# A change to a kernel

A Trainium2 kernel in Tile. Each change is traced through the code before it is run; then its result is given, and at the end why.

## The inputs

The reference program's inputs, by name, type and shape:

~~~text
x: float32 [4, 512, 128, 64]
L0_conv_ln_attn_g: float32 [8192]
L0_conv_ln_attn_b: float32 [8192]
L0_conv_ln_freq_g: float32 [8192]
L0_conv_ln_freq_b: float32 [8192]
L0_conv_ln_time_g: float32 [8192]
L0_conv_ln_time_b: float32 [8192]
L0_conv_Wk: float32 [8192, 64]
L0_conv_Wv: float32 [8192, 64]
L0_conv_Wr: float32 [8192, 64]
L0_conv_Wo: float32 [64, 8192]
L0_conv_w_decay: float32 [64]
L0_conv_freq_W: float32 [64, 64, 3]
L0_conv_freq_b: float32 [64]
L0_conv_time_W: float32 [8192, 1, 3]
L0_conv_time_b: float32 [8192]
L0_conv_time_ln_g: float32 [8192]
L0_conv_time_ln_b: float32 [8192]
L0_conv_ffn_W1: float32 [64, 256]
L0_conv_ffn_b1: float32 [256]
L0_conv_ffn_W2: float32 [256, 64]
L0_conv_ffn_b2: float32 [64]
L1_conv_w_real: float32 [64, 128, 128]
L1_conv_w_imag: float32 [64, 128, 128]
~~~

## The kernel

This version passes the check below.

~~~python
from contextlib import ExitStack
import numpy as np
import concourse.bass as bass
import concourse.tile as tile
from concourse import mybir
from concourse.masks import make_identity
from concourse._compat import with_exitstack
F32 = mybir.dt.float32
AF = mybir.ActivationFunctionType
ALU = mybir.AluOpType
PSUM = bass.MemoryType.PSUM
DRAM = bass.MemoryType.DRAM
P = 128
T = 512
NF = 128
H = 64
D = NF * H
NCH = D // P
SL = 512
NS = D // SL
NPR = NCH // 2
NT = T // P
S = 64
FF = 4 * H
M = 128
KMA = 25
HALO = KMA // 2
MODES = np.concatenate([np.arange(0, M, 2), np.arange(1, M, 2)])
EPS = 1e-5
G1, B1, G2, B2, G3, B3, TB, G4, B4, W0, W1, W2 = range(12)
@with_exitstack
def conv_seq_kernel(
    ctx: ExitStack,
    tc: tile.TileContext,
    x: bass.AP,
    xt: bass.AP,
    vecs: bass.AP,
    wkvr: bass.AP,
    wo: bass.AP,
    wdec: bass.AP,
    wconv: bass.AP,
    fbias: bass.AP,
    w1: bass.AP,
    fb1: bass.AP,
    w2: bass.AP,
    fb2: bass.AP,
    wri: bass.AP,
    dft: bass.AP,
    dfte: bass.AP,
    idft: bass.AP,
    avg: bass.AP,
    avgh: bass.AP,
    out: bass.AP,
):
    B = x.shape[0]
    dram = ctx.enter_context(tc.tile_pool(name="dram", bufs=1, space=DRAM))
    x4 = [dram.tile([T, D], F32, tag=f"x4_{b}", name=f"x4_{b}") for b in range(B)]
    layer0(tc, dram, x, xt, vecs, wkvr, wo, wdec, wconv, fbias, w1, fb1, w2, fb2, x4)
    layer1(tc, x4, wri, dft, dfte, idft, avg, avgh, out)
@with_exitstack
def layer0(ctx, tc, dram, x, xt, vecs, wkvr, wo, wdec, wconv, fbias, w1, fb1, w2, fb2, x4):
    nc = tc.nc
    B = x.shape[0]
    x2d = [dram.tile([NCH, P, T], F32, tag=f"x2_{b}", name=f"x2_{b}") for b in range(B)]
    tod = [dram.tile([NCH, P, T], F32, tag=f"to_{b}", name=f"to_{b}") for b in range(B)]
    cgd = dram.tile([NCH, P], F32, tag="cgd", name="cgd")
    const = ctx.enter_context(tc.tile_pool(name="const", bufs=1))
    fr = ctx.enter_context(tc.tile_pool(name="fr", bufs=3))
    bk = ctx.enter_context(tc.tile_pool(name="bk", bufs=2))
    rowp = ctx.enter_context(tc.tile_pool(name="rowp", bufs=1))
    tiny = ctx.enter_context(tc.tile_pool(name="tiny", bufs=2))
    ps_a = ctx.enter_context(tc.tile_pool(name="ps_a", bufs=1, space=PSUM))
    ps_c = ctx.enter_context(tc.tile_pool(name="ps_c", bufs=1, space=PSUM))
    ps_s = ctx.enter_context(tc.tile_pool(name="ps_s", bufs=1, space=PSUM))
    ps_m = ctx.enter_context(tc.tile_pool(name="ps_m", bufs=1, space=PSUM))
    ps_p = ctx.enter_context(tc.tile_pool(name="ps_p", bufs=1, space=PSUM))
    def two(pool, tag):
        return pool.tile([P, 2, SL], F32, tag=tag, name=tag)
    ident = const.tile([P, P], F32, name="ident")
    make_identity(nc, ident)
    mhalf = const.tile([P, NT], F32, name="mhalf")
    nc.gpsimd.memset(mhalf, -0.5)
    ones = const.tile([P, 32], F32, name="ones")
    nc.gpsimd.memset(ones, 1.0)
    pick = const.tile([P, 2], F32, name="pick")
    nc.gpsimd.memset(pick, 0.0)
    for q in range(4):
        nc.gpsimd.memset(pick[32 * q : 32 * q + 1, q % 2 : q % 2 + 1], 1.0 / D)
    onesd = const.tile([P, 1], F32, name="onesd")
    nc.gpsimd.memset(onesd, 1.0 / D)
    def load(name, src):
        t = const.tile(list(src.shape), F32, name=name)
        nc.scalar.dma_start(t, src)
        return t
    vec = load("vec", vecs)
    wc_sb = load("wc_sb", wconv)
    dec = load("dec", wdec)
    fb_sb = load("fb_sb", fbias)
    w1_sb = load("w1_sb", w1)
    fb1_sb = load("fb1_sb", fb1)
    w2_sb = load("w2_sb", w2)
    fb2_sb = load("fb2_sb", fb2)
    sel = const.tile([P, 2, 2, S], F32, name="sel")
    for k in range(2):
        for i in range(2):
            nc.vector.tensor_copy(sel[:, k, i, :], ident[:, k * S : (k + 1) * S])
    nc.scalar.activation(dec, dec, AF.Exp)
    nc.scalar.activation(dec, dec, AF.Exp, scale=-1.0)
    decb = const.tile([P, T], F32, name="decb")
    nc.vector.tensor_copy(decb, dec.to_broadcast([P, T]))
    cb = const.tile([P, NCH], F32, name="cb")
    cgr = const.tile([P, NCH // 4, P], F32, name="cgr")
    tb_all = const.tile([P, NCH], F32, name="tb_all")
    fix = const.tile([P, NCH, 2], F32, name="fix")
    def prepare():
        cg = tiny.tile([P, NCH], F32, tag="t0", name="cg", bufs=1)
        pc = two(ps_c, "c")
        for k, v in ((0, B2), (1, G2)):
            o = pc[:, k, :]
            nc.tensor.matmul(o[:, 0:NCH], lhsT=wc_sb[:, 0:P], rhs=vec[:, v, :], start=True, stop=True)
            nc.tensor.matmul(
                o[0:H, 1:NCH], lhsT=wc_sb[H:P, P:], rhs=vec[H:P, v, 0 : NCH - 1], start=False, stop=True,
                skip_group_check=True,
            )
            nc.tensor.matmul(
                o[H:P, 0 : NCH - 1], lhsT=wc_sb[0:H, P:], rhs=vec[0:H, v, 1:NCH], start=False, stop=True,
                skip_group_check=True,
            )
        nc.vector.tensor_scalar(cb, pc[:, 0, 0:NCH], fb_sb, None, ALU.add)
        nc.vector.tensor_scalar_mul(cg, pc[:, 1, 0:NCH], -1.0)
        pg = two(ps_c, "c")
        nc.tensor.transpose(pg[0:NCH, 0, 0:P], cg, ident)
        cgt = tiny.tile([NCH, P], F32, tag="cgt", name="cgt", bufs=1)
        nc.vector.tensor_copy(cgt, pg[0:NCH, 0, 0:P])
        nc.scalar.dma_start(cgd, cgt)
        cg4 = cgd.rearrange("(i q) p -> q i p", q=4)
        for q in range(4):
            nc.scalar.dma_start(cgr[32 * q : 32 * q + 1, :, :], cg4[q : q + 1])
        t0 = tiny.tile([P, NCH], F32, tag="t0", name="t0", bufs=1)
        t1 = tiny.tile([P, NCH], F32, tag="t1", name="t1", bufs=1)
        nc.vector.tensor_tensor(t0, vec[:, W0, :], vec[:, B3, :], ALU.mult)
        nc.vector.tensor_tensor(t1, vec[:, W1, :], vec[:, B3, :], ALU.mult)
        nc.vector.tensor_tensor(t1, t1, t0, ALU.add)
        nc.vector.tensor_scalar_mul(fix[:, :, 0], t1, -1.0)
        nc.vector.tensor_scalar_mul(fix[:, :, 1], t0, -1.0)
        nc.vector.tensor_tensor(tb_all, vec[:, W2, :], vec[:, B3, :], ALU.mult)
        nc.vector.tensor_tensor(tb_all, tb_all, t1, ALU.add)
        nc.vector.tensor_tensor(tb_all, tb_all, vec[:, TB, :], ALU.add)
        for k in (W0, W1, W2):
            nc.vector.tensor_tensor(vec[:, k, :], vec[:, k, :], vec[:, G3, :], ALU.mult)
    sums = {}
    def rsqrt(rs, var):
        nc.gpsimd.tensor_scalar(rs, var, EPS, None, ALU.add)
        nc.gpsimd.tensor_tensor(rs, rs, mhalf, ALU.pow)
    def cols(name):
        return tiny.tile([P, NT], F32, tag=name, name=name)
    def spread(ps, col):
        for t in range(NT):
            nc.tensor.matmul(
                ps[:, t * P : (t + 1) * P], lhsT=col[:, t : t + 1].to_broadcast([P, P]), rhs=ident,
                start=True, stop=True,
            )
    def add_up(st, i, pair, squares, first, last):
        for j in range(2):
            for k, src in ((0, pair), (1, squares)):
                q = 2 * j + k
                nc.tensor.matmul(
                    st[32 * q : 32 * q + 32, :], lhsT=ones, rhs=src[:, j, :],
                    start=first, stop=last,
                )
    def finish(st, bank, tag):
        s_sb = rowp.tile([P, SL], F32, tag="s", name="s_sb")
        nc.scalar.copy(s_sb, st)
        yield CHAIN
        pm = bank()
        for t in range(NT):
            nc.tensor.matmul(
                pm[:, 2 * t : 2 * t + 2], lhsT=s_sb[:, t * P : (t + 1) * P], rhs=pick,
                start=True, stop=True,
            )
        me = tiny.tile([P, NT, 2], F32, tag=f"me{tag}", name="me")
        nc.vector.tensor_copy(me.rearrange("p t k -> p (t k)"), pm[:, 0 : 2 * NT])
        return me[:, :, 0], me[:, :, 1]
    def moments(mean, square, tag):
        var, rs, mrs = cols(f"var{tag}"), cols(f"rs{tag}"), cols(f"mrs{tag}")
        nc.vector.tensor_tensor(var, mean, mean, ALU.mult)
        nc.vector.tensor_tensor(var, square, var, ALU.subtract)
        rsqrt(rs, var)
        nc.vector.tensor_tensor(mrs, mean, rs, ALU.mult)
        return rs, mrs
    def rows(bank, a, b, names):
        both = rowp.tile([P, 2, SL], F32, tag=names, name=names)
        for k, col in enumerate((a, b)):
            pb = bank()
            spread(pb, col)
            nc.scalar.copy(both[:, k, :], pb)
            yield CHAIN
        return both[:, 0, :], both[:, 1, :]
    def pair_of(row):
        return row.unsqueeze(1).to_broadcast([P, 2, SL])
    def load_x(b, i):
        xp = fr.tile([P, 2, SL], F32, tag="xp", name="xp")
        nc.sync.dma_start(xp, xt[b, 2 * i : 2 * i + 2].rearrange("c p t -> p c t"))
        return xp
    def c_bank():
        return two(ps_c, "c")
    def of_a():
        return two(ps_a, "a")[:, 0, :]
    def of_p():
        return ps_p.tile([P, SL], F32, tag="p", name="p")
    projected = {}
    scanned = {}
    carried = {}
    causal = {}
    scale = {}
    opened = {}
    begin = {}
    free_s = [True]
    held = [False]
    def project(b):
        pa = two(ps_m, "m") if b == 1 else two(ps_a, "a")
        held[0] = b == 1
        if b == 0:
            psum_w = two(ps_m, "m")
            psum_q = ps_p.tile([P, SL], F32, tag="p", name="psum_q")
            st = ps_s.tile([P, SL], F32, tag="s", name="st")
        else:
            stt = rowp.tile([P, NT, NS, 6], F32, tag="stt", name="stt")
        waiting = None
        for i in range(NPR):
            first, last = i == 0, i == NPR - 1
            if b == 0:
                wq = two(fr, "x1")[:, :, 0 : 4 * S + 1]
            else:
                both = fr.tile([P, 2, 4 * S + SL], F32, tag="wx", name="both", bufs=2)
                wq, xk = both[:, :, 0 : 4 * S], both[:, :, 4 * S :]
            nc.sync.dma_start(wq[:, :, 0 : 4 * S], wkvr[2 * i : 2 * i + 2].rearrange("c p s -> p c s"))
            xp = load_x(b, i)
            if b == 0:
                nc.gpsimd.memset(wq[:, :, 4 * S :], 1.0)
                for j in range(2):
                    c = 2 * i + j
                    at = dict(start=c == 0, stop=c == NCH - 1)
                    w = wq[:, j, :]
                    nc.tensor.matmul(psum_w[:, 0, 0:2], lhsT=w[:, 0:P], rhs=vec[:, G1 : B1 + 1, c], **at)
                    nc.tensor.matmul(psum_w[0:S, 1, 0:2], lhsT=w[:, P : P + S], rhs=vec[:, G1 : B1 + 1, c], **at)
                    nc.tensor.matmul(psum_q[S:P, 0 : S + 1], lhsT=w[:, P + S : P + 2 * S], rhs=w[:, P + S :], **at)
                sq1 = bk.tile([P, 2, SL], F32, tag="sq", name="sq1")
                nc.scalar.activation(sq1, xp, AF.Square)
                if waiting is not None:
                    add_up(st, *waiting, i == 1, False)
                waiting = i, xp, sq1
            else:
                s, h = i // 2, i % 2 * 2
                nc.sync.dma_start(
                    xk, x[b, h * P : (h + 2) * P, s * SL : (s + 1) * SL].rearrange("(t p) d -> p t d", p=P)
                )
                for t in range(2):
                    nc.vector.bn_stats(stt[:, h + t, s, :], xk[:, t, :])
            for j in range(2):
                w = wq[:, j, 0 : 3 * S]
                nc.vector.tensor_scalar_mul(w, w, vec[:, G1, 2 * i + j : 2 * i + j + 1])
            for j in range(2):
                for k in range(2):
                    nc.tensor.matmul(
                        pa[:, k, :], lhsT=wq[:, j, k * P : (k + 1) * P], rhs=xp[:, j, :],
                        start=first and j == 0, stop=last and j == 1,
                    )
                yield 1.0
        if b == 0:
            add_up(st, *waiting, False, True)
        kvrg = rowp.tile([P, 2, SL], F32, tag="kvrg", name="kvrg")
        nc.scalar.copy(kvrg, pa)
        held[0] = False
        if b == 0:
            projected[b] = kvrg, st, psum_w, psum_q
        else:
            projected[b] = kvrg, stt
    def scan(b):
        kvrg, *left = projected.pop(b)
        bank = of_p if b == 1 else of_a
        rs, sq = cols("rs1"), cols("sq1")
        mean = cols("mean1")
        var = cols("var1")
        if b == 0:
            st, psum_w, psum_q = left
            m1, s1 = yield from finish(st, bank, 1)
            nc.vector.tensor_copy(mean, m1)
            nc.vector.tensor_copy(sq, s1)
            nc.vector.tensor_tensor(var, mean, mean, ALU.mult)
            nc.vector.tensor_tensor(var, sq, var, ALU.subtract)
        else:
            stt, = left
            mv = tiny.tile([P, NT, 2], F32, tag="mv", name="mv")
            for t in range(NT):
                nc.vector.bn_aggr(mv[:, t, :], stt[:, t, :, :])
            nc.vector.tensor_copy(mean, mv[:, :, 0])
            nc.vector.tensor_tensor(sq, mean, mean, ALU.mult)
            nc.vector.tensor_tensor(sq, sq, mv[:, :, 1], ALU.add)
            nc.vector.tensor_copy(var, mv[:, :, 1])
        rsqrt(rs, var)
        if b == 0:
            w_sb = const.tile([P, 2, 2], F32, name="w_sb")
            nc.vector.tensor_copy(w_sb[:, 0, :], psum_w[:, 0, 0:2])
            nc.vector.tensor_copy(w_sb[0:S, 1, :], psum_w[0:S, 1, 0:2])
            pw = bank()
            for q, (k, n) in enumerate(((0, P), (1, P), (0, S))):
                nc.tensor.matmul(
                    pw[:, 2 * q : 2 * q + 2], lhsT=sel[0:n, k, :, :].rearrange("p i s -> p (i s)"),
                    rhs=w_sb[0:n, q // 2, :], start=True, stop=True,
                )
            gw = sums["gw"] = const.tile([P, 3], F32, name="gw")
            bw = sums["bw"] = const.tile([P, 3], F32, name="bw")
            pw3 = pw[:, 0:6].rearrange("p (q k) -> p q k", k=2)
            nc.vector.tensor_scalar_mul(gw, pw3[:, :, 0], -1.0)
            nc.vector.tensor_copy(bw, pw3[:, :, 1])
            qo = sums["qo"] = const.tile([P, S + 1], F32, name="qo")
            nc.vector.tensor_copy(qo[S:P, 0:S], psum_q[S:P, 0:S])
            nc.vector.tensor_scalar_mul(qo[S:P, S:], psum_q[S:P, S : S + 1], 1.0 / D)
        gw, bw, qo = sums["gw"], sums["bw"], sums["qo"]
        rb, mb = yield from rows(bank, rs, mean, "rm3")
        if b == 0:
            kv = two(fr, "x1")
        else:
            kv = fr.tile([P, 2, 4 * S + SL], F32, tag="wx", name="kv", bufs=2)[:, :, 0:SL]
        for k in range(2):
            pk = bank()
            nc.tensor.matmul(
                pk, lhsT=sel[:, k, :, :].rearrange("p i s -> p (i s)"), rhs=kvrg[:, 0, :],
                start=True, stop=True,
            )
            nc.vector.scalar_tensor_tensor(kv[:, k, :], mb, gw[:, k : k + 1], pk, ALU.mult, ALU.add)
            nc.vector.tensor_tensor(kv[:, k, :], kv[:, k, :], rb, ALU.mult)
            yield CHAIN
        pr = bank()
        nc.tensor.matmul(
            pr, lhsT=sel[0:S, 0, :, :].rearrange("p i s -> p (i s)"), rhs=kvrg[0:S, 1, :],
            start=True, stop=True,
        )
        rg = rowp.tile([P, SL], F32, tag="rg", name="rg")
        nc.vector.scalar_tensor_tensor(rg, mb, gw[:, 2:3], pr, ALU.mult, ALU.add)
        nc.vector.tensor_tensor(rg, rg, rb, ALU.mult)
        nc.scalar.activation(rg, rg, AF.Sigmoid, bias=bw[:, 2:3])
        nc.vector.tensor_scalar(kv[:, 1, :], kv[:, 1, :], bw[:, 1:2], None, ALU.add)
        nc.vector.scalar_tensor_tensor(kv[:, 0, :], kv[:, 0, :], bw[:, 0:1], kv[:, 1, :], ALU.add, ALU.mult)
        state = rowp.tile([P, SL], F32, tag="state", name="state")
        nc.vector.tensor_tensor_scan(state, decb, kv[:, 0, :], 0.0, ALU.mult, ALU.add)
        rst = rowp.tile([P, SL], F32, tag="rst", name="rst", bufs=2)
        nc.vector.tensor_tensor(rst, rg, state, ALU.mult)
        yield CHAIN
        pq = bank()
        nc.tensor.matmul(pq[S:P, :], lhsT=qo[S:P, 0:S], rhs=rst[S:P, :], start=True, stop=True)
        hs = rowp.tile([P, SL], F32, tag="rg", name="hs")
        nc.vector.scalar_tensor_tensor(hs[S:P, :], kvrg[S:P, 1, :], 2.0, pq[S:P, :], ALU.mult, ALU.add)
        nc.vector.tensor_tensor(hs[S:P, :], hs[S:P, :], rst[S:P, :], ALU.mult)
        yield CHAIN
        pe = bank()
        for t in range(NT):
            tt = slice(t * P, (t + 1) * P)
            nc.tensor.matmul(pe[:, t : t + 1], lhsT=rst[S:P, tt], rhs=qo[S:P, S:], start=True, stop=True)
            nc.tensor.matmul(pe[:, NT + t : NT + t + 1], lhsT=hs[S:P, tt], rhs=onesd[S:P, :], start=True, stop=True)
        mean2 = cols("mean2")
        nc.vector.tensor_tensor(mean2, pe[:, 0:NT], mean, ALU.add)
        nc.vector.tensor_tensor(sq, pe[:, NT : 2 * NT], sq, ALU.add)
        rs, mrs = moments(mean2, sq, 2)
        scanned[b] = rst, rs, mrs
        yield CHAIN
    def attend_and_convolve(b):
        rst, rs, mrs = scanned.pop(b)
        rb, mb = yield from rows(of_a, rs, mrs, "rm")
        st = ps_s.tile([P, SL], F32, tag="s", name="st")
        free_s[0] = False
        x1s, zs, waiting = {}, {}, {}
        def attend(i):
            xp = load_x(b, i)
            wo_sb = fr.tile([P, P], F32, tag="wo", name="wo_sb")
            nc.sync.dma_start(wo_sb, wo[:, i, :])
            at = two(ps_a, "a")
            for j in range(2):
                js = slice(j * S, (j + 1) * S)
                nc.tensor.matmul(at[:, j, :], lhsT=wo_sb[js, :], rhs=rst[js, :], start=True, stop=True)
            x1 = x1s[i] = fr.tile([P, 2, SL], F32, tag="x1", name="x1")
            nc.vector.tensor_tensor(x1, at, xp, ALU.add)
            z = zs[i] = fr.tile([P, 2, SL], F32, tag="z", name="z", bufs=4)
            for j in range(2):
                c = 2 * i + j
                nc.vector.scalar_tensor_tensor(z[:, j, :], x1[:, j, :], vec[:, G2, c : c + 1], rb, ALU.mult, ALU.mult)
        def convolve(i):
            z = zs[i]
            cv = c_bank() if i % 2 or held[0] else two(ps_m, "m")
            for j in range(2):
                q = (2 * i + j) % 4 * 32
                nc.tensor.matmul(
                    cv[:, j, :], lhsT=cgr[q : q + 1, i // 2, :], rhs=mb[q : q + 1, :], start=True, stop=False
                )
            for j in range(2):
                if 2 * i + j > 0:
                    prev = z[:, 0, :] if j else zs[i - 1][:, 1, :]
                    nc.tensor.matmul(cv[0:H, j, :], lhsT=wc_sb[H:P, P:], rhs=prev[H:P, :], start=False,
                                     stop=False)
                if 2 * i + j < NCH - 1:
                    after = zs[i + 1][:, 0, :] if j else z[:, 1, :]
                    nc.tensor.matmul(cv[H:P, j, :], lhsT=wc_sb[0:H, P:], rhs=after[0:H, :], start=False,
                                     stop=False)
            for j in range(2):
                nc.tensor.matmul(cv[:, j, :], lhsT=wc_sb[:, 0:P], rhs=z[:, j, :], start=False, stop=True)
            for j in range(2):
                c = 2 * i + j
                nc.scalar.activation(cv[:, j, :], cv[:, j, :], AF.Gelu_apprx_tanh, bias=cb[:, c : c + 1])
            x2 = two(bk, "x2")
            nc.vector.tensor_tensor(x2, cv, x1s.pop(i), ALU.add)
            nc.gpsimd.dma_start(x2d[b][2 * i : 2 * i + 2].rearrange("c p t -> p c t"), x2)
            sq2 = bk.tile([P, 2, SL], F32, tag="sq", name="sq2")
            nc.scalar.activation(sq2, x2, AF.Square)
            zs.pop(i - 1, None)
            waiting[i] = x2, sq2
        for i in range(NPR + 3):
            if i < NPR:
                attend(i)
                yield 1.0
            if 1 < i < NPR + 2:
                convolve(i - 2)
                yield 5.0
            if i > 2:
                add_up(st, i - 3, *waiting.pop(i - 3), i == 3, i == NPR + 2)
                yield 1.0
        begin[attend_and_convolve], free_s[0] = b + 1, True
        mean3, sq3 = yield from finish(st, of_a, 3)
        carried[b] = moments(mean3, sq3, 3)
    def spare(tag, n):
        return fr.tile([P, 2, n], F32, tag=tag, name=tag, bufs={"z": 4, "wx": 2}.get(tag, 3))
    def fetch(tag, src, b, i):
        t = bk.tile([P, 2, SL + 2], F32, tag=tag, name=tag, bufs=3 if tag == "kx" else 2)[:, :, 0:SL]
        nc.sync.dma_start(t, src[b][2 * i : 2 * i + 2].rearrange("c p t -> p c t"))
        return t
    def convolve_time(b):
        bank = of_a if b == B - 1 else of_p
        rb, mb = yield from rows(bank, *carried.pop(b), "rm" if b == B - 1 else "rm3")
        st = bank()
        waiting = {}
        for i in range(NPR + 2):
            if i > 1:
                add_up(st, i - 2, *waiting.pop(i - 2), i == 2, i == NPR + 1)
            if i < NPR:
                if b == B - 1:
                    x2, xr, to = spare("xp", SL), spare("x1", SL), spare("z", SL)
                    xh = spare("wx", 4 * S + SL)[:, :, 0 : SL + 2]
                    sq = two(bk, "sq")
                    nc.sync.dma_start(x2, x2d[b][2 * i : 2 * i + 2].rearrange("c p t -> p c t"))
                else:
                    x2, xr, to = fetch("kx", x2d, b, i), two(bk, "kd"), bk.tile([P, 2, SL], F32, tag="k3", name="to", bufs=3)
                    xh = bk.tile([P, 2, SL + 2], F32, tag="kh", name="xh")
                    sq = bk.tile([P, 2, SL], F32, tag="sq4", name="sq4", bufs=2)
                nc.vector.tensor_tensor(xr, x2, pair_of(rb), ALU.mult)
                nc.gpsimd.memset(xh[:, :, 0:2], 0.0)
                nc.vector.tensor_tensor(xh[:, :, 2:], xr, pair_of(mb), ALU.subtract)
                for j in range(2):
                    c = slice(2 * i + j, 2 * i + j + 1)
                    nc.scalar.activation(
                        to[:, j, :], xh[:, j, 2:], AF.Identity, bias=tb_all[:, c], scale=vec[:, W2, c]
                    )
                    for k, w in ((1, W1), (0, W0)):
                        nc.vector.scalar_tensor_tensor(
                            to[:, j, :], xh[:, j, k : SL + k], vec[:, w, c], to[:, j, :], ALU.mult, ALU.add
                        )
                cc = slice(2 * i, 2 * i + 2)
                nc.gpsimd.tensor_tensor(to[:, :, 0:2], to[:, :, 0:2], fix[:, cc, :], ALU.add)
                nc.gpsimd.dma_start(tod[b][cc].rearrange("c p t -> p c t"), to)
                nc.scalar.activation(sq, to, AF.Square)
                waiting[i] = to, sq
            yield 7.0
        mean, sq = yield from finish(st, bank, 4)
        causal[b] = moments(mean, sq, 4)
    def residual(b, i):
        rb, mb = scale[b]
        x2 = fetch("kx", x2d, b, i)
        to = fetch("kh", tod, b, i)
        d = two(bk, "kd")
        nc.vector.tensor_tensor(d, to, pair_of(rb), ALU.mult)
        nc.vector.tensor_tensor(d, d, pair_of(mb), ALU.subtract)
        x3 = spare("z", SL) if b == B - 1 and i == 0 else bk.tile([P, 2, SL], F32, tag="k3", name="x3", bufs=3)
        for j in range(2):
            c = slice(2 * i + j, 2 * i + j + 1)
            nc.scalar.activation(d[:, j, :], d[:, j, :], AF.Identity, bias=vec[:, B4, c], scale=vec[:, G4, c])
        nc.vector.tensor_tensor(x3, d, x2, ALU.add)
        return x3
    def open_feed(b):
        last = b == B - 1
        scale[b] = yield from rows(of_a if last else of_p, *causal.pop(b), "rm3" if last else "rm4")
        opened[b] = residual(b, 0)
        yield CHAIN
    def feed_forward(b):
        x3s = {0: opened.pop(b)}
        mids, x4s, obs = {}, {}, {}
        def widen(c, m):
            x3 = x3s[c // 2][:, c % 2, :]
            pm = c_bank() if m else two(ps_m, "m")
            for h in range(2):
                hs = slice(h * H, (h + 1) * H)
                nc.tensor.matmul(
                    pm[:, h, :], lhsT=w1_sb[hs, m * P : (m + 1) * P], rhs=x3[hs, :], start=True, stop=True
                )
            mid = mids[c, m] = bk.tile([P, 2, SL], F32, tag="mid", name="mid", bufs=4)
            nc.scalar.activation(mid, pm, AF.Gelu_apprx_tanh, bias=fb1_sb[:, m : m + 1])
        def narrow(c):
            pa = ps_p.tile([P, SL], F32, tag="p", name="pa")
            for m in range(2):
                mid = mids.pop((c, m))
                for h in range(2):
                    nc.tensor.matmul(
                        pa[h * H : (h + 1) * H, :], lhsT=w2_sb[:, m, :], rhs=mid[:, h, :],
                        start=(m == 0), stop=(m == 1),
                    )
            x4t = x4s[c] = bk.tile([P, SL], F32, tag="x4t", name="x4t", bufs=3)
            nc.vector.scalar_tensor_tensor(x4t, pa, fb2_sb, x3s[c // 2][:, c % 2, :], ALU.add, ALU.add)
            if c % 2:
                x3s.pop(c // 2)
        def store(c):
            x4t = x4s.pop(c)
            pool, tag = (ps_s, "s") if free_s[0] else (ps_p, "p")
            pt = pool.tile([P, NT, P], F32, tag=tag, name="pt")
            for t in range(NT):
                nc.tensor.transpose(pt[:, t, :], x4t[:, t * P : (t + 1) * P], ident)
            s = c // 4
            if c % 4 == 0:
                obs[s] = bk.tile([P, NT, SL], F32, tag="ob", name="ob")
            nc.scalar.copy(obs[s][:, :, c % 4 * P : (c % 4 + 1) * P], pt)
            if c % 4 == 3:
                nc.gpsimd.dma_start(
                    x4[b][:, s * SL : (s + 1) * SL].rearrange("(t p) d -> p t d", p=P), obs.pop(s)
                )
        for c in range(NCH + 2):
            if c < NCH:
                widen(c, 0)
                widen(c, 1)
            if c % 2 == 0 and c // 2 + 1 < NPR:
                x3s[c // 2 + 1] = residual(b, c // 2 + 1)
            yield 2.0
            if 0 < c <= NCH:
                narrow(c - 1)
            if c > 1:
                store(c - 2)
            yield 2.5
    CHAIN = 6.0
    def run(b, stages):
        for stage, share in stages:
            for weight in stage(b):
                yield weight * share / whole[stage]
    def in_turn(leads, *pairs):
        at, running = [0.0, 0.0], [None, None]
        def step(k):
            n = int(at[k])
            b, *stages = pairs[n][k]
            if running[k] is None:
                first = stages[0][0]
                if first in needed and b not in needed[first] or begin.get(first, b) < b:
                    return False
                running[k] = run(b, stages)
            share = next(running[k], None)
            if share is None:
                running[k] = None
                at[k] = n + 1.0
            else:
                at[k] = min(at[k] + share, n + 0.999)
            return True
        while min(at) < len(pairs):
            n = int(at[0])
            lead = leads[n] + (leads[n + 1] - leads[n]) * (at[0] - n) if n < len(pairs) else 0.0
            k = 1 if at[1] < at[0] + lead else 0
            if at[k] >= len(pairs) or not step(k):
                step(1 - k)
    def nothing(b):
        yield 1.0
    J, Z, A, C, O, F = project, scan, attend_and_convolve, convolve_time, open_feed, feed_forward
    begin[A] = 0
    needed = {A: scanned, C: carried, O: causal, F: opened}
    whole = {
        J: 2.0 * NPR, Z: 7 * CHAIN, A: 7.0 * NPR + 3 * CHAIN, C: 7.0 * (NPR + 2) + 3 * CHAIN, O: 3 * CHAIN,
        F: 4.5 * (NCH + 2), nothing: 1.0,
    }
    with tc.manual_schedule(engines={nc.tensor.engine}):
        for _ in project(0):
            pass
        prepare()
        in_turn(
            (0.12, 0.12, 0.08, 0.04, 0.08, 0.02, -0.05, 0.08, 0.0),
            ((0, (Z, 0.12), (A, 0.88)), (1, (J, 0.88), (Z, 0.12))),
            ((0, (C, 1.0)), (1, (A, 1.0))),
            ((0, (O, 0.05), (F, 0.95)), (2, (J, 0.88), (Z, 0.12))),
            ((1, (C, 1.0)), (2, (A, 1.0))),
            ((1, (O, 0.05), (F, 0.95)), (3, (J, 0.88), (Z, 0.12))),
            ((2, (C, 1.0)), (3, (A, 1.0))),
            ((2, (O, 0.05), (F, 0.95)), (3, (C, 0.95), (O, 0.05))),
            ((3, (F, 1.0)), (3, (nothing, 1.0))),
        )
@with_exitstack
def layer1(ctx, tc, x4, wri, dft, dfte, idft, avg, avgh, out):
    nc = tc.nc
    B = len(x4)
    CG = 4
    G = 2
    const = ctx.enter_context(tc.tile_pool(name="const1", bufs=1))
    spec = ctx.enter_context(tc.tile_pool(name="spec", bufs=1))
    io = ctx.enter_context(tc.tile_pool(name="io", bufs=2))
    ps = ctx.enter_context(tc.tile_pool(name="ps", bufs=4, space=PSUM))
    def load(name, src):
        t = const.tile(list(src.shape), F32, name=name)
        nc.scalar.dma_start(t, src)
        return t
    dft_sb = load("dft_sb", dft)
    dfte_sb = load("dfte_sb", dfte)
    idft_sb = load("idft_sb", idft)
    avg_sb = load("avg_sb", avg)
    avgh_sb = load("avgh_sb", avgh)
    def bank(tag):
        return ps.tile([P, SL], F32, tag=tag, name=tag)
    def by_c(row):
        return row.rearrange("p (a c l) -> p a l c", c=H, l=2)
    def by_n(row):
        return row.rearrange("p (a l c) -> p a l c", c=H, l=2)
    def evacuate(i, dst, src):
        if i % 2:
            nc.scalar.copy(dst, src)
        else:
            nc.vector.tensor_copy(dst, src)
    def slab(b, s):
        xin = io.tile([P, NT, SL], F32, tag="xin", name="xin", bufs=3)
        nc.sync.dma_start(
            xin, x4[b][:, s * SL : (s + 1) * SL].rearrange("(c p) d -> p c d", p=P)
        )
        return xin
    def transform(b, xf):
        for s in range(NS):
            c = slice(s * SL, (s + 1) * SL)
            xin = slab(b, s)
            edge = io.tile([H, SL], F32, tag="edge", name="edge")
            for r in range(2):
                nc.gpsimd.dma_start(edge[32 * r : 32 * r + HALO, :], x4[b][0:HALO, c])
                nc.gpsimd.dma_start(edge[32 * r + HALO : 32 * r + 2 * HALO, :], x4[b][T - HALO : T, c])
            uv = []
            for op in (ALU.add, ALU.subtract):
                t = io.tile([P, 2, SL], F32, tag=f"uv{len(uv)}", name="uv")
                nc.vector.tensor_tensor(t, xin[:, 0:2, :], xin[:, 2:4, :], op)
                uv.append(t)
            pf = [bank("a"), bank("a")]
            for r in range(2):
                at = slice(32 * r, 32 * r + 2 * HALO)
                for h in range(2):
                    hs = slice(h * H, (h + 1) * H)
                    nc.tensor.matmul(pf[r][hs, :], lhsT=dfte_sb[at, hs], rhs=edge[at, :], start=True, stop=False)
            for r in range(2):
                for i in range(2):
                    for h in range(2):
                        nc.tensor.matmul(
                            pf[r][h * H : (h + 1) * H, :], lhsT=dft_sb[:, h, i, r, :], rhs=uv[h][:, i, :],
                            start=False, stop=(i == 1),
                        )
            for r in range(2):
                nc.scalar.copy(by_c(xf[:, r, c]), by_n(pf[r]))
    def mix(xf):
        xc = xf.rearrange("p b r (a c l) -> p b r a c l", c=H, l=2)
        for g in range(H // CG):
            w = io.tile([P, CG, 3, M], F32, tag="w", name="w")
            nc.sync.dma_start(w[:, :, 0:2, :], wri[:, g * CG : (g + 1) * CG, :, :])
            nc.gpsimd.tensor_scalar(w[:, :, 2, :], w[:, :, 1, :], -1.0, 0.0, ALU.mult, ALU.add)
            for q in range(CG // 2):
                c0 = g * CG + 2 * q
                py = [bank("b"), bank("b")]
                for r in range(2):
                    for j in range(2):
                        o = py[r][:, j * G * NF : (j + 1) * G * NF]
                        nc.tensor.matmul(
                            o, lhsT=w[:, 2 * q + j, r, :], rhs=xc[:, :, 0, :, c0 + j, :], start=True,
                            stop=False,
                        )
                        nc.tensor.matmul(
                            o, lhsT=w[:, 2 * q + j, 2 if r == 0 else 0, :], rhs=xc[:, :, 1, :, c0 + j, :],
                            start=False, stop=True,
                        )
                for r in range(2):
                    for b in range(G):
                        evacuate(
                            b,
                            xc[:, b, r, :, c0 : c0 + 2, :],
                            py[r].rearrange("p (c b a l) -> p b a c l", c=2, b=G, l=2)[:, b],
                        )
    def invert(b, xf):
        halves = {}
        def waves(s):
            c = slice(s * SL, (s + 1) * SL)
            out = []
            for i in range(2):
                eo = [bank("a"), bank("a")]
                for r in range(2):
                    for h in range(2):
                        hs = slice(h * H, (h + 1) * H)
                        nc.tensor.matmul(
                            eo[h], lhsT=idft_sb[hs, r, i, :], rhs=xf[hs, r, c],
                            start=(r == 0), stop=(r == 1),
                        )
                even = io.tile([P, SL], F32, tag="even", name="even")
                nc.scalar.copy(even, eo[0])
                pm = io.tile([P, 2, SL], F32, tag=f"uv{i}", name="pm")
                for k, op in enumerate((ALU.add, ALU.subtract)):
                    nc.vector.tensor_tensor(pm[:, k, :], even, eo[1], op)
                out.append(pm)
            halves[s] = out
        def trends(s):
            c = slice(s * SL, (s + 1) * SL)
            xin = slab(b, s)
            halo = io.tile([P, SL], F32, tag="halo", name="halo")
            for j in range(NT):
                at = 32 * j
                if j > 0:
                    nc.sync.dma_start(halo[at : at + HALO, :], x4[b][j * P - HALO : j * P, c])
                    at += HALO
                if j + 1 < NT:
                    nc.sync.dma_start(halo[at : at + HALO, :], x4[b][(j + 1) * P : (j + 1) * P + HALO, c])
            po = [bank("b") for _ in range(NT)]
            for j in range(NT):
                nc.tensor.matmul(po[j], lhsT=avg_sb[:, j, :], rhs=xin[:, j, :], start=True, stop=False)
            for j in range(NT):
                at = slice(32 * j, 32 * j + (HALO if j in (0, NT - 1) else 2 * HALO))
                nc.tensor.matmul(po[j], lhsT=avgh_sb[at, :], rhs=halo[at, :], start=False, stop=True)
            pm = halves.pop(s)
            for j in range(NT):
                nc.vector.tensor_tensor(by_n(xin[:, j, :]), by_n(po[j]), by_c(pm[j % 2][:, j // 2, :]), ALU.add)
            nc.scalar.dma_start(out[b, :, c].rearrange("(c p) d -> p c d", p=P), xin)
        for s in range(NS + 1):
            if s < NS:
                waves(s)
            if s > 0:
                trends(s - 1)
    with tc.manual_schedule(engines={nc.tensor.engine}):
        for b0 in range(0, B, G):
            xf = spec.tile([P, G, 2, D], F32, tag="xf", name="xf")
            for b in range(G):
                transform(b0 + b, xf[:, b, :, :])
            mix(xf)
            for b in range(G):
                invert(b0 + b, xf[:, b, :, :])
def _constants():
    a = np.zeros((T, T))
    for t in range(T):
        for s in range(t - HALO, t + KMA - HALO):
            a[t, min(max(s, 0), T - 1)] += 1.0 / KMA
    around = np.zeros((T, T))
    for t in range(T):
        for s in range(t - HALO, t + KMA - HALO):
            around[t, s % T] += 1.0 / KMA
    k, n = MODES, np.arange(T)
    angle = 2.0 * np.pi * ((k[:, None] * n[None, :]) % T) / T
    waves = np.stack([np.cos(angle), -np.sin(angle)])
    dft = waves @ (np.eye(T) - around)
    dft = np.stack([dft[:, :H, : T // 2], dft[:, H:, : T // 2]])
    at = np.concatenate([np.arange(HALO), np.arange(T - HALO, T)])
    edge = (waves @ (around - a))[:, :, at]
    dfte = np.zeros((2, 32, M))
    dfte[:, : 2 * HALO] = edge.transpose(0, 2, 1)
    weight = np.where(k == 0, 1.0, 2.0)[:, None] / T
    idft = waves * weight
    idft[1, k == 0] = 0.0
    tiles = [slice(i * P, (i + 1) * P) for i in range(NT)]
    avg = np.stack([a[s, s].T for s in tiles], axis=1)
    avgh = np.zeros((NT, 32, P))
    for j, s in enumerate(tiles):
        at = [t for t in range(s.start - HALO, s.start) if t >= 0]
        at += [t for t in range(s.stop, s.stop + HALO) if t < T]
        avgh[j, : len(at)] = a[s][:, at].T
    c = {
        "dft": dft.transpose(3, 0, 1, 2).reshape(2, P, 2, 2, H).transpose(1, 2, 0, 3, 4),
        "dfte": dfte.reshape(2 * 32, M),
        "idft": idft[:, :, : T // 2].reshape(2, M, 2, P).transpose(1, 0, 2, 3),
        "avg": avg,
        "avgh": avgh.reshape(P, P),
    }
    return {n: v.astype(np.float32) for n, v in c.items()}
def _inputs(x, i):
    def cols(v):
        return v.reshape(NCH, P).T
    time_w = i["time_W"].reshape(D, 3)
    vecs = [i[n] for n in ("ln_attn_g", "ln_attn_b", "ln_freq_g", "ln_freq_b", "ln_time_g")]
    vecs += [i[n] for n in ("ln_time_b", "time_b", "time_ln_g", "time_ln_b")]
    vecs += [time_w[:, k] for k in range(3)]
    wkvr = np.concatenate([i["Wk"], i["Wv"], i["Wr"], i["Wo"].T], axis=1)
    wo = i["Wo"].reshape(S, NPR, 2, P).transpose(2, 0, 1, 3)
    taps = i["freq_W"].transpose(2, 1, 0)
    wconv = np.zeros((P, 3 * H), np.float32)
    for a in range(2):
        for b in range(2):
            wconv[a * H : (a + 1) * H, b * H : (b + 1) * H] = taps[a - b + 1]
    wconv[H:, 2 * H :] = taps[0]
    wconv[:H, 2 * H :] = taps[2]
    b = x.shape[0]
    a = {
        "x": x.reshape(b, T, D),
        "xt": x.reshape(b, T, D).transpose(0, 2, 1).reshape(b, NCH, P, T),
        "vecs": np.stack([cols(v) for v in vecs], axis=1),
        "wkvr": wkvr.reshape(NCH, P, 4 * S),
        "wo": wo.reshape(P, NPR, P),
        "wdec": np.concatenate([i["w_decay"]] * 2)[:, None],
        "wconv": wconv,
        "fbias": np.concatenate([i["freq_b"]] * 2)[:, None],
        "w1": np.concatenate([i["ffn_W1"]] * 2, axis=0),
        "fb1": i["ffn_b1"].reshape(2, P).T,
        "w2": i["ffn_W2"].reshape(2, P, H).transpose(1, 0, 2),
        "fb2": np.concatenate([i["ffn_b2"]] * 2)[:, None],
        "wri": np.stack([i["w_real"], i["w_imag"]], axis=2)[:, MODES][..., MODES].transpose(1, 0, 2, 3),
        **_constants(),
    }
    return {n: np.ascontiguousarray(v) for n, v in a.items()}
def kernel(**inputs):
    import concourse.bacc as _bacc
    from concourse.bass_utils import run_bass_kernel_spmd as _run
    given = {n.split("_conv_", 1)[-1]: np.asarray(v) for n, v in inputs.items()}
    x = given.pop("x")
    arrays = _inputs(x, given)
    nc = _bacc.Bacc("TRN2", target_bir_lowering=False, num_devices=1)
    args = [nc.dram_tensor(f"in_{n}", v.shape, F32, kind="ExternalInput").ap() for n, v in arrays.items()]
    args.append(nc.dram_tensor("out_0", (x.shape[0], T, D), F32, kind="ExternalOutput").ap())
    with tile.TileContext(nc) as tc:
        conv_seq_kernel(tc, *args)
    r = _run(nc, [{f"in_{n}": v for n, v in arrays.items()}], core_ids=[0])
    return r.results[0]["out_0"].reshape(x.shape)
~~~

## The check

Each version is built for the chip and then run in the instruction-level simulator with its race detector on. The run must end, and the outputs must be finite and agree with the reference within bounds. A version can fail by a data race, a semaphore race, a deadlock, NaN or inf, wrong values, a read of memory that it has not written, or a refusal by the build. The simulator fills memory that was never written with NaN and refuses most reads of bytes that still belong to an earlier tile. Tile gives a tile its slot at its first write; tiles of one tag take their slots in the order in which the code first writes them, while other ready work may be reordered; a deadlock over slots is found when the kernel is built.

## Change 1, to the kernel above

~~~diff
--- before.py
+++ after.py
@@ -63,7 +63,7 @@
     B = x.shape[0]
     x2d = [dram.tile([NCH, P, T], F32, tag=f"x2_{b}", name=f"x2_{b}") for b in range(B)]
     tod = [dram.tile([NCH, P, T], F32, tag=f"to_{b}", name=f"to_{b}") for b in range(B)]
-    cgd = dram.tile([NCH, P], F32, tag="cgd", name="cgd")
+    cgd = dram.tile([NCH, 2, P], F32, tag="cgd", name="cgd")
     const = ctx.enter_context(tc.tile_pool(name="const", bufs=1))
     fr = ctx.enter_context(tc.tile_pool(name="fr", bufs=3))
     bk = ctx.enter_context(tc.tile_pool(name="bk", bufs=2))
@@ -108,14 +108,18 @@
     nc.scalar.activation(dec, dec, AF.Exp, scale=-1.0)
     decb = const.tile([P, T], F32, name="decb")
     nc.vector.tensor_copy(decb, dec.to_broadcast([P, T]))
-    cb = const.tile([P, NCH], F32, name="cb")
-    cgr = const.tile([P, NCH // 4, P], F32, name="cgr")
+    ends = [const.tile([P, 8, H], F32, name=f"ends{k}") for k in range(2)]
+    for t in ends:
+        nc.gpsimd.memset(t, 0.0)
+    at_one = const.tile([P, 2], F32, name="at_one")
+    nc.vector.tensor_tensor(at_one[:, 0:1], ident[:, 1:2], ident[:, H + 1 : H + 2], ALU.add)
+    nc.vector.tensor_scalar(at_one[:, 1:2], at_one[:, 0:1], -1.0, 1.0, ALU.mult, ALU.add)
     tb_all = const.tile([P, NCH], F32, name="tb_all")
     fix = const.tile([P, NCH, 2], F32, name="fix")
     def prepare():
-        cg = tiny.tile([P, NCH], F32, tag="t0", name="cg", bufs=1)
+        both = tiny.tile([P, 2, NCH], F32, tag="t0", name="both", bufs=1)
         pc = two(ps_c, "c")
-        for k, v in ((0, B2), (1, G2)):
+        for k, v in ((0, G2), (1, B2)):
             o = pc[:, k, :]
             nc.tensor.matmul(o[:, 0:NCH], lhsT=wc_sb[:, 0:P], rhs=vec[:, v, :], start=True, stop=True)
             nc.tensor.matmul(
@@ -126,18 +130,16 @@
                 o[H:P, 0 : NCH - 1], lhsT=wc_sb[0:H, P:], rhs=vec[0:H, v, 1:NCH], start=False, stop=True,
                 skip_group_check=True,
             )
-        nc.vector.tensor_scalar(cb, pc[:, 0, 0:NCH], fb_sb, None, ALU.add)
-        nc.vector.tensor_scalar_mul(cg, pc[:, 1, 0:NCH], -1.0)
+        nc.vector.tensor_scalar_mul(both[:, 0, :], pc[:, 0, 0:NCH], -1.0)
+        nc.vector.tensor_scalar(both[:, 1, :], pc[:, 1, 0:NCH], fb_sb, None, ALU.add)
         pg = two(ps_c, "c")
-        nc.tensor.transpose(pg[0:NCH, 0, 0:P], cg, ident)
-        cgt = tiny.tile([NCH, P], F32, tag="cgt", name="cgt", bufs=1)
-        nc.vector.tensor_copy(cgt, pg[0:NCH, 0, 0:P])
-        nc.scalar.dma_start(cgd, cgt)
-        cg4 = cgd.rearrange("(i q) p -> q i p", q=4)
-        for q in range(4):
-            nc.scalar.dma_start(cgr[32 * q : 32 * q + 1, :, :], cg4[q : q + 1])
-        t0 = tiny.tile([P, NCH], F32, tag="t0", name="t0", bufs=1)
-        t1 = tiny.tile([P, NCH], F32, tag="t1", name="t1", bufs=1)
+        nc.tensor.transpose(pg[:, 0, 0:P], both.rearrange("p k c -> p (k c)"), ident)
+        cgt = tiny.tile([P, P], F32, tag="cgt", name="cgt", bufs=1)
+        nc.vector.tensor_copy(cgt, pg[:, 0, 0:P])
+        for k in range(2):
+            nc.scalar.dma_start(cgd[:, k, :], cgt[k * NCH : (k + 1) * NCH, :])
+        t01 = tiny.tile([P, 2, NCH], F32, tag="t0", name="t01", bufs=1)
+        t0, t1 = t01[:, 0, :], t01[:, 1, :]
         nc.vector.tensor_tensor(t0, vec[:, W0, :], vec[:, B3, :], ALU.mult)
         nc.vector.tensor_tensor(t1, vec[:, W1, :], vec[:, B3, :], ALU.mult)
         nc.vector.tensor_tensor(t1, t1, t0, ALU.add)
@@ -368,51 +370,65 @@
     def attend_and_convolve(b):
         rst, rs, mrs = scanned.pop(b)
         rb, mb = yield from rows(of_a, rs, mrs, "rm")
+        nc.vector.tensor_scalar(mb, mb, at_one[:, 1:2], at_one[:, 0:1], ALU.mult, ALU.add)
         st = ps_s.tile([P, SL], F32, tag="s", name="st")
         free_s[0] = False
-        x1s, zs, waiting = {}, {}, {}
+        x1s, zs, ws, waiting = {}, {}, {}, {}
         def attend(i):
             xp = load_x(b, i)
             wo_sb = fr.tile([P, P], F32, tag="wo", name="wo_sb")
             nc.sync.dma_start(wo_sb, wo[:, i, :])
+            if i % 4 == 0:
+                for h in range(2):
+                    nc.sync.dma_start(
+                        ends[i // 4 % 2][h * H : h * H + 2, :, :],
+                        cgd[2 * i : 2 * i + 8, :, h * H : (h + 1) * H].rearrange("c k h -> k c h"),
+                    )
             at = two(ps_a, "a")
             for j in range(2):
                 js = slice(j * S, (j + 1) * S)
                 nc.tensor.matmul(at[:, j, :], lhsT=wo_sb[js, :], rhs=rst[js, :], start=True, stop=True)
+            wcs = fr.tile([P, 2, P + H], F32, tag="wcs", name="wcs", bufs=4)
+            for j in range(2):
+                c = 2 * i + j
+                ws[c] = wcs[:, j, :]
+                nc.scalar.mul(wcs[:, j, :], wc_sb, vec[:, G2, c : c + 1])
             x1 = x1s[i] = fr.tile([P, 2, SL], F32, tag="x1", name="x1")
             nc.vector.tensor_tensor(x1, at, xp, ALU.add)
-            z = zs[i] = fr.tile([P, 2, SL], F32, tag="z", name="z", bufs=4)
+            z = fr.tile([P, 2, SL], F32, tag="z", name="z", bufs=4)
+            for j in range(2):
+                zs[2 * i + j] = z[:, j, :]
+            nc.vector.tensor_tensor(z, x1, pair_of(rb), ALU.mult)
+        def convolve(i):
+            cv = c_bank() if i % 2 or held[0] else two(ps_m, "m")
+            for j in range(2):
+                c, o = 2 * i + j, 2 * i + 1 - j
+                if c > 0:
+                    nc.tensor.matmul(
+                        cv[0:H, j, :], lhsT=ws[c - 1][H:P, P:], rhs=zs[c - 1][H:P, :], start=j == 0, stop=False
+                    )
+                if c < NCH - 1:
+                    nc.tensor.matmul(
+                        cv[H:P, j, :], lhsT=ws[c + 1][0:H, P:], rhs=zs[c + 1][0:H, :], start=j == 0, stop=False
+                    )
+                for h in range(2):
+                    hs = slice(h * H, (h + 1) * H)
+                    nc.tensor.matmul(
+                        cv[hs, 1 - j, :], lhsT=ends[i // 4 % 2][hs, o % 8, :], rhs=mb[hs, :],
+                        start=j == 0 or (o == 0 and h == 0), stop=False,
+                    )
             for j in range(2):
                 c = 2 * i + j
-                nc.vector.scalar_tensor_tensor(z[:, j, :], x1[:, j, :], vec[:, G2, c : c + 1], rb, ALU.mult, ALU.mult)
-        def convolve(i):
-            z = zs[i]
-            cv = c_bank() if i % 2 or held[0] else two(ps_m, "m")
-            for j in range(2):
-                q = (2 * i + j) % 4 * 32
-                nc.tensor.matmul(
-                    cv[:, j, :], lhsT=cgr[q : q + 1, i // 2, :], rhs=mb[q : q + 1, :], start=True, stop=False
-                )
-            for j in range(2):
-                if 2 * i + j > 0:
-                    prev = z[:, 0, :] if j else zs[i - 1][:, 1, :]
-                    nc.tensor.matmul(cv[0:H, j, :], lhsT=wc_sb[H:P, P:], rhs=prev[H:P, :], start=False,
-                                     stop=False)
-                if 2 * i + j < NCH - 1:
-                    after = zs[i + 1][:, 0, :] if j else z[:, 1, :]
-                    nc.tensor.matmul(cv[H:P, j, :], lhsT=wc_sb[0:H, P:], rhs=after[0:H, :], start=False,
-                                     stop=False)
-            for j in range(2):
-                nc.tensor.matmul(cv[:, j, :], lhsT=wc_sb[:, 0:P], rhs=z[:, j, :], start=False, stop=True)
-            for j in range(2):
-                c = 2 * i + j
-                nc.scalar.activation(cv[:, j, :], cv[:, j, :], AF.Gelu_apprx_tanh, bias=cb[:, c : c + 1])
+                nc.tensor.matmul(cv[:, j, :], lhsT=ws[c][:, 0:P], rhs=zs[c], start=False, stop=True)
+            nc.scalar.activation(cv, cv, AF.Gelu_apprx_tanh)
             x2 = two(bk, "x2")
             nc.vector.tensor_tensor(x2, cv, x1s.pop(i), ALU.add)
             nc.gpsimd.dma_start(x2d[b][2 * i : 2 * i + 2].rearrange("c p t -> p c t"), x2)
             sq2 = bk.tile([P, 2, SL], F32, tag="sq", name="sq2")
             nc.scalar.activation(sq2, x2, AF.Square)
-            zs.pop(i - 1, None)
+            for c in (2 * i - 2, 2 * i - 1):
+                zs.pop(c, None)
+                ws.pop(c, None)
             waiting[i] = x2, sq2
         for i in range(NPR + 3):
             if i < NPR:
~~~

### Trace

**1. The hunks.**
- H1: DRAM `cgd` becomes [64, 2, 128].
- H2: `cb` and `cgr` go. New are `ends[0..1]` [128, 8, 64] (GpSimd memset to 0) and `at_one` [128, 2]. `both` [128, 2, 64] takes tag "t0", and the PSUM halves of `pc` swap.
- H3: `both` is filled and transposed into `pg[:, 0, 0:P]`. `cgt` is [128, 128]. Two DMAs write `cgd`. `t01` replaces `t0` and `t1`.
- H4: `mb` is rewritten in place. DMAs load `ends` when `i % 4 == 0`. New tag "wcs" [128, 2, 192], bufs 4. `z = x1*rb`. `convolve` gets new matmuls and start flags, one Gelu without bias, and new pops.

**2. `prepare`.** `both[:,0]` = −conv(G2) and `both[:,1]` = conv(B2)+fbias. After the transpose, `cgt` rows 0–63 hold cg and rows 64–127 hold cb, so `cgd[c,0,:]` = cg and `cgd[c,1,:]` = cb. All 128 rows are written. Tag "t0" has bufs 1: `both` is last read by the transpose, which does not depend on `t01`, so the slot is released without a cycle.

**3. `at_one` and `mb`.** Column 0 is 1 on partitions 1 and 65, and column 1 is 1 minus that. `mb*at_one[:,1] + at_one[:,0]` makes rows 1 and 65 equal 1 and keeps mrs elsewhere. `ident` is written before it is read. `rb` is the other half of the tile and is untouched. In A, `mb` is read only by the `ends` matmuls.

**4. Algebra.** `ends[..][hH + k, c', :]` = `cgd[2i + c', k, hH:(h+1)H]`. Against `mb[hs]`, row 0 gives cg·mrs, row 1 gives cb·1, and rows 2–63 are zero times finite values. Scaling the rows of `wc_sb` by `G2[:, c]` equals scaling z of chunk c. The neighbour terms use `ws[c-1]` with `zs[c-1]` and `ws[c+1]` with `zs[c+1]`, which matches. For pair i the group base is 8·(i//4). At i=5, o=11 gives 11%8=3, which is chunk 8+3.

**5. Is `ends` overwritten while still needed?** Loop trip i traces `attend(i)` and then `convolve(i-2)`.
- `attend(4)` loads `ends[1]`, while convolve(2) and (3) read `ends[0]`.
- `attend(8)` reloads `ends[0]`. Its last reader, convolve(3), was traced at trip 5, and convolve(6) and (7) read `ends[1]`.
- `attend(28)` loads `ends[1]` with `cgd[56:64]`, which is in bounds.
- The next batch's A is held by `begin.get(first, b) < b` until `begin[A] = b + 1`, set after the loop.

The indexing holds.

**6. Slots and dictionaries.** `convolve(i)` reads chunks 2i−1 to 2i+2, that is pairs i−1, i and i+1, with pair i+2 already traced. Four "wcs" tiles are live against bufs 4, the same count as "z". `attend(i+3)` reuses the slot of pair i−1, whose last reader `convolve(i)` was traced a trip earlier. The pops at the end of `convolve(i)` drop 2i−2 and 2i−1, and `convolve(i+1)` needs 2i+1 upward. No slot cycle forms.

**7. Start flags.** `cv[:,0]` is bank 0 and `cv[:,1]` is bank 1. The Trainium skill, "PSUM — Partial Sum Buffer", states that a starting matmul clears the written-bits of the whole bank, on the quadrants it writes only.
- Middle i, j=0: bank 0 rows 0–63 start, bank 0 rows 64–127 start, and bank 1 starts on both halves through `ends`. At j=1 everything accumulates.
- i=0, j=0: c=0 skips the first matmul, so bank 0 rows 0–63 are not yet started. At j=1, o=0 and h=0 start them.
- i=31, j=1: c=63 skips a term into bank 1, which `ends` had already started.

Every half-bank is started exactly once, before any accumulation.

**8. Row tiles per bank.** The same page warns that TensorE writes from different row tiles into one bank collide, and measures this per bank × quadrant. Tile gives two TensorE instructions queue order only. The sequence below is written as bank, output rows, row tile:
- j=0: (0, 0–63, 64), (0, 64–127, 0), (1, 0–63, 0), (1, 64–127, 64).
- j=1: (1, 0–63, 64), (1, 64–127, 0), (0, 0–63, 0), (0, 64–127, 64).

The question is whether two row tiles reach the same quadrants close together. Bank 1 rows 0–63 are written from row tile 0 at instruction 3 and from row tile 64 at instruction 5. Between them stands instruction 4, which uses row tile 64 and columns 64–127. Instruction 5 occupies tile (64, 0), distinct from (0, 0) of instruction 3 and from (64, 64) of instruction 4.

The Trainium skill, "TensorE: Matmul & The Clock Gate", states that matmuls on distinct tiles run concurrently, starting about 4 ns apart, while a 512-column matmul lasts far longer. Start and end order alone do not keep the writes apart. Instruction 5's tile was last used by instruction 1, so it waits for 1 at most. Instructions 1–4 fill four distinct tiles and run together, so 3 ends just after 1, and 5 may start while 3 still drains into bank 1 rows 0–63. Instructions 4 and 6 stand in the same relation on rows 64–127.

**9. The old sequence.** It opened with two single-row matmuls of full width into different banks. The neighbour pair then wrote disjoint quadrants of each bank. Its first neighbour matmul (bank 0, row tile 64) followed a bank-0 write from row tile 0 two instructions earlier, so spacing alone does not separate the two versions. For even i, q is 0 and 32, and the write into bank 0 rows 0–63 from tile 64 shares no array rows with either opener. The passing kernel therefore already holds this two-apart pattern. The suspicion of step 8 stays open but weakened, since the new order adds no closer pair. Adjacent same-bank instructions (1/2, 3/4, 4/5, 5/6, 7/8) all write different quadrants.

**10. Space and legality.** Per partition:
- Added: `ends` 4096 B, `wcs` 4×1536 = 6144 B, "t0" +256 B.
- Removed: `cgr` 8192 B, `cb` 256 B, `t1` 256 B.
- `cgt` stays 512 B.

Net growth is about 1.8 KiB, and the total depends on padding. The fact that `t1` was folded into "t0" suggests a tight budget. `nc.scalar.mul` with a [P,1] pointer fits ScalarE's scale operand. The Gelu over two banks has the operand form of `mid, pm`. Operand starts are 0 or 64.

**11. Forecast.** Values, flags, slots and first writes all close. Two risks remain possible but not certain: a row-tile collision between instructions 3 and 5 in bank 1, and SBUF space. The riskiest new access is the `ends` matmul into `cv[hs, 1 - j, :]`. The order of the output halves keeps same-quadrant writers from adjacency, and `o == 0 and h == 0` supplies the missing start. A pass is expected.

Verdict before the run: it passes the check (chance of passing: 62 in 100).

### Result

The version failed with a data race.

~~~text
PsumBankConflict: PSUM bank conflict (core 0): PE WRITE(c_1230) and the earlier PE WRITE(c_1230) both use PSUM bank 3, partitions 0-31, and nothing orders them: the earlier instruction is PE instruction #544 and engine PE is only synchronized with PE instructions through #540. PSUM collision: two Tensor Engine matmuls from different row tiles (stationary operands at SBUF partitions 0 and 64, tiling mode 64x64) write the same PSUM bank quadrant (partitions 0-63 and 0-63) without ordering. The PE array runs different row tiles of one tiling mode concurrently; on trn2 this is NRT error 1004 (PSUM_COLLISION) at 4 or more fp32 columns per matmul and silently wrong sums at 1-2 columns.
Prior Instruction I-1232 :  PE Matmult out=[dt.float32@c_1230_set+512:[[1024, 64], [1, 512]]] in=[dt.float32@rm_1145_set+512:[[1024, 64], [1, 512]], dt.float32@ends0_142_set+64:[[512, 64], [1, 64]]] start_tensor_calc=True stop_tensor_calc=False tile_size=(64, 64) tile_position=(0, 0) 
Current Instruction I-1234 :  PE Matmult out=[dt.float32@c_1230_set+512:[[1024, 64], [1, 512]]] in=[dt.float32@z_1189_set+65536:[[1024, 64], [1, 512]], dt.float32@wcs_1184_set+24704:[[384, 64], [1, 64]]] start_tensor_calc=False stop_tensor_calc=False tile_size=(64, 64) tile_position=(64, 0) 
~~~

## Trying a fix

Step 8 found it: in bank 1, rows 0-63, I-1232 (`ends`, tile (0, 0)) is its instruction 3 and I-1234 (`ws[c - 1]`, tile (64, 0)) its instruction 5, both 64x64. The repair tried here is to give the half-width matmuls of each bank half one row tile; crossing the halves of `ends` also mends bank 0.

~~~diff
--- before.py
+++ after.py
@@ -383,5 +383,5 @@
                     nc.sync.dma_start(
                         ends[i // 4 % 2][h * H : h * H + 2, :, :],
-                        cgd[2 * i : 2 * i + 8, :, h * H : (h + 1) * H].rearrange("c k h -> k c h"),
+                        cgd[2 * i : 2 * i + 8, :, (1 - h) * H : (2 - h) * H].rearrange("c k h -> k c h"),
                     )
             at = two(ps_a, "a")
@@ -414,6 +414,7 @@
                 for h in range(2):
                     hs = slice(h * H, (h + 1) * H)
+                    ks = slice((1 - h) * H, (2 - h) * H)
                     nc.tensor.matmul(
-                        cv[hs, 1 - j, :], lhsT=ends[i // 4 % 2][hs, o % 8, :], rhs=mb[hs, :],
+                        cv[hs, 1 - j, :], lhsT=ends[i // 4 % 2][ks, o % 8, :], rhs=mb[ks, :],
                         start=j == 0 or (o == 0 and h == 0), stop=False,
                     )
~~~

Output rows 0-63 now come only from row tile 64, rows 64-127 only from row tile 0, in both banks. The load and the read cross alike, and `mb` rows 0, 1 and 64, 65 hold equal values, so sums and start flags stand. No space is added. The remaining risk is a fault that the first one hid, such as the full-width matmul closing two half-width groups. Chance of passing: 88 in 100.

The patched version passed the check.

The pass confirms that one row tile per bank half clears the conflict, and that the full-width closing matmuls stand; the patched version was not run on a chip. The "only" of the try holds for the half-width matmuls alone: each closing matmul reads all 128 partitions and writes both halves of its bank. The patch cures the fault and keeps all of the change. The half-width matmuls of `convolve` no longer use tiles (0, 0) and (64, 64). The neighbour matmuls were no place to mend, since their tiles follow the halves of `zs` they read.

## Why change 1 failed

The rule that decides is in the Trainium skill, "PSUM — Partial Sum Buffer": two TensorE writes from different row tiles of one tiling mode into one bank × quadrant collide, with error 1004 from 4 fp32 columns. These matmuls write 512, so a chip can be harmed too.

Before the change the openers were one row deep and 128 wide, likely another tiling mode, and the neighbours reached each bank half from one row tile.

The trace in hindsight. Step 8 named the reported pair. Step 9 then discounted it: "The passing kernel therefore already holds this two-apart pattern." It took spacing as the thing to compare, and did not compare tiling modes.

The cited PSUM page measures the collision for row tiles of one tiling mode. The old opener `cgr[q : q + 1, i // 2, :]` is 1 × 128 against 64 × 64 neighbours. The new `ends[i // 4 % 2][hs, o % 8, :]` has the neighbours' shape and comes from the other row tile. The patched version keeps that shape and that order of instructions and changes only the row tile, so spacing was not what had to change.

Step 11, "keeps same-quadrant writers from adjacency", is no protection. Step 8's own table also holds 1/7 and 2/8 in bank 0, which were not examined. At i=0 instruction 1 is skipped, so no earlier matmul of that `convolve` held tile (64, 0), against step 8's "last used by instruction 1".

The items of step 10 sum to 1792 B and leave out `at_one`, 8 B before padding. That risk was no fault, since the kernel built.

To carry over. When a change adds or reshapes partial-array matmuls into a shared PSUM tile, list the bank, output quadrants, row tile and tile size of each. Two of the same tile size from different row tiles on one bank × quadrant need real ordering or one common row tile, since neither queue order nor the mere presence of another matmul in between gives such ordering.
